# A denser schedule of row selections by matrix product in both graph layers, with a shorter gather lead

A Trainium2 kernel in raw Bass, reviewed for correctness before it was run.

## The reference

~~~python
import numpy as np
import jax
import jax.numpy as jnp
def _softmax(x, axis=-1):
    return jax.nn.softmax(x, axis=axis)
def _gelu(x):
    return jax.nn.gelu(x, approximate=True)
def _silu(x):
    return jax.nn.silu(x)
def _sigmoid(x):
    return jax.nn.sigmoid(x)
def _layernorm(x, axis=-1, eps=1e-05):
    m = jnp.mean(x, axis=axis, keepdims=True)
    v = jnp.var(x, axis=axis, keepdims=True)
    return (x - m) / jnp.sqrt(v + eps)
def _scatter_add(tgt, idx, src, axis=0):
    return tgt.at[idx].add(src)
def _segment_sum(src, seg, n):
    return jax.ops.segment_sum(src, seg, n)
kernel_name = 'mk_gnn_resnorm_d2_gnn_r8_4248de'
def setup_inputs(seed: int=0):
    np.random.seed(seed)
    _w = jnp.asarray
    def _rec_inputs():
        import jax
        import jax.numpy as jnp
        _gk = jax.random.key(seed)
        x = -0.0001006 + 1 * jax.random.normal(jax.random.fold_in(_gk, 1), (12500, 48), jnp.float32)
        src = jax.random.randint(jax.random.fold_in(_gk, 2), (200000,), 0, 12500, jnp.int32)
        dst = jax.random.randint(jax.random.fold_in(_gk, 3), (200000,), 0, 12500, jnp.int32)
        _o = jnp.argsort(dst, stable=True)
        src = src[_o]
        dst = dst[_o]
        edge_attr_32 = 0.000189758 + 1.00013 * jax.random.normal(jax.random.fold_in(_gk, 12), (200000, 32), jnp.float32)
        edge_attr_48 = -4.21973e-05 + 0.999841 * jax.random.normal(jax.random.fold_in(_gk, 13), (200000, 48), jnp.float32)
        return (x, src, dst, edge_attr_32, edge_attr_48)
    x, src, dst, edge_attr_32, edge_attr_48 = _rec_inputs()
    def _L0_gnn_setup():
        import jax, jax.numpy as jnp
        import numpy as np
        N_NODES = 12500
        key = jax.random.key(seed)
        k1, k2, k3, k4, k5, k6 = jax.random.split(key, 6)
        node_dim, edge_dim, hidden = (48, 32, 128)
        E = 200000
        x = jax.random.normal(k1, (N_NODES, node_dim), dtype=jnp.float32)
        edge_index = jax.random.randint(k2, (2, E), 0, N_NODES, dtype=jnp.int64)
        edge_attr = jax.random.normal(k3, (E, edge_dim), dtype=jnp.float32)
        in_dim = 2 * node_dim + edge_dim
        s1 = 1.0 / np.sqrt(in_dim)
        s2 = 1.0 / np.sqrt(hidden)
        W1 = jax.random.uniform(k4, (in_dim, hidden), minval=-s1, maxval=s1, dtype=jnp.float32)
        b1 = jax.random.uniform(k5, (hidden,), minval=-s1, maxval=s1, dtype=jnp.float32)
        W2 = jax.random.uniform(k6, (hidden, node_dim), minval=-s2, maxval=s2, dtype=jnp.float32)
        b2 = jnp.zeros((node_dim,), dtype=jnp.float32)
        return {'x': x, 'edge_index': edge_index, 'edge_attr': edge_attr, 'W1': W1, 'b1': b1, 'W2': W2, 'b2': b2}
    _L0_gnn_all = _L0_gnn_setup()
    _L0_gnn_in = {k: v for k, v in _L0_gnn_all.items() if k in ('W1', 'b1', 'W2', 'b2')}
    del _L0_gnn_all
    def _L1_gnn_setup():
        import jax, jax.numpy as jnp
        import numpy as np
        N_NODES = 12500
        N_EDGES = 200000
        D_FEAT = 48
        key = jax.random.key(seed)
        k1, k2, k3, k4 = jax.random.split(key, 4)
        node_feat = jax.random.normal(k1, (N_NODES, D_FEAT), dtype=jnp.float32)
        edge_feat = jax.random.normal(k2, (N_EDGES, D_FEAT), dtype=jnp.float32)
        src = jax.random.randint(k3, (N_EDGES,), 0, N_NODES, dtype=jnp.int32)
        dst = jax.random.randint(k4, (N_EDGES,), 0, N_NODES, dtype=jnp.int32)
        eps = jnp.zeros((1,), dtype=jnp.float32)
        return {'node_feat': node_feat, 'edge_feat': edge_feat, 'src': src, 'dst': dst, 'eps': eps}
    _L1_gnn_all = _L1_gnn_setup()
    _L1_gnn_in = {k: v for k, v in _L1_gnn_all.items() if k in ('eps',)}
    del _L1_gnn_all
    return {'x': x, 'src': src, 'dst': dst, 'edge_attr_32': edge_attr_32, 'edge_attr_48': edge_attr_48, 'L0_gnn_W1': _L0_gnn_in['W1'], 'L0_gnn_b1': _L0_gnn_in['b1'], 'L0_gnn_W2': _L0_gnn_in['W2'], 'L0_gnn_b2': _L0_gnn_in['b2'], 'L1_gnn_eps': _L1_gnn_in['eps']}
def reference(x, src, dst, edge_attr_32, edge_attr_48, L0_gnn_W1, L0_gnn_b1, L0_gnn_W2, L0_gnn_b2, L1_gnn_eps):
    import jax
    import jax.numpy as jnp
    def _L0_gnn_ref(x, edge_index, edge_attr, W1, b1, W2, b2):
        import jax, jax.numpy as jnp
        import numpy as np
        N_NODES = 12500
        src, dst = (edge_index[0], edge_index[1])
        x_i = x[dst]
        x_j = x[src]
        tmp = jnp.concatenate([x_i, x_j, edge_attr], axis=1)
        h = jax.nn.relu(tmp @ W1 + b1)
        msg = h @ W2 + b2
        out = jax.ops.segment_sum(msg, dst, num_segments=N_NODES)
        return out
    def _L1_gnn_ref(node_feat, edge_feat, src, dst, eps):
        import jax, jax.numpy as jnp
        import numpy as np
        N_NODES = 12500
        N_EDGES = 200000
        D_FEAT = 48
        m = jax.nn.relu(node_feat[src] + edge_feat)
        neigh = jax.ops.segment_sum(m, dst, num_segments=N_NODES)
        return (1.0 + eps[0]) * node_feat + neigh
    edge_index = jnp.stack([src, dst])
    x = _layernorm(x + _L0_gnn_ref(x, edge_index, edge_attr_32, L0_gnn_W1, L0_gnn_b1, L0_gnn_W2, L0_gnn_b2), axis=-1)
    x = _layernorm(x + _L1_gnn_ref(x, edge_attr_48, src, dst, L1_gnn_eps), axis=-1)
    return x
_drawn_inputs = setup_inputs
def setup_inputs(seed=0):
    import zlib
    import numpy as np
    out = dict(_drawn_inputs(seed))
    spreads = {'L0_gnn_b2': (0.0, 0.1)}
    factors = {}
    for name, (base, spread) in spreads.items():
        noise = np.random.default_rng([zlib.crc32(name.encode()), seed]).standard_normal(out[name].shape)
        drawn = base * np.exp(spread * noise) if base else spread * noise
        out[name] = jnp.asarray(drawn.astype(out[name].dtype))
    for name, factor in factors.items():
        out[name] = (out[name] * factor).astype(out[name].dtype)
    return out
~~~

## The kernel before

This version passed the check below.

Parts that the change does not touch are left out, as marked.

~~~python
import math
from contextlib import ExitStack
import concourse.bass as bass
from concourse import mybir
F32 = mybir.dt.float32
F32R = mybir.dt.float32r
I32 = mybir.dt.int32
U32 = mybir.dt.uint32
ALU = mybir.AluOpType
ACT = mybir.ActivationFunctionType
AX = mybir.AxisListType
N = 12500
D = 48
DE = 32
H = 128
E = 200000
P = 128
TILES = 4
GE = P * TILES
UNROLL = 4
WIN = 48
GROUPS = -(-E // GE)
ITERS = -(-GROUPS // UNROLL)
LAST = GROUPS - 1 - (ITERS - 1) * UNROLL
SLOTS = ITERS * UNROLL
EPAD = SLOTS * GE
HALVES = SLOTS // 2
CHUNKS = 10
CN = N // CHUNKS
CB = 10
NP = CN // CB
PAIRS = SLOTS // 2
PARTS = 2
RING = 8
TALL = P // 2
HB = CB // 2
PIECES = 2 * CHUNKS
EARLY = CHUNKS - 1
NORM_ITER = ITERS - 1 - 2 * EARLY
ACCW = P * ITERS
XROWS = N + 1
TROWS = -(-(XROWS + P) // P) * P
NORM_EPS = 1e-5
PLACED = 3
BANKS = 4
SPLIT_X = 8
FIRST_PICK, LAST_PICK = SPLIT_X + PIECES // 2 + 1, 2 * (ITERS - 4)
SPLIT_X1 = LAST_PICK + 2
LAST_HALVES = ((EARLY - 1, 1), (EARLY, 1))
ROUND = 1.5 * 2 ** 23
FIRST = 4
LISTED, SPLITS = 4, 4
SRC_AT = PIECES * HB * D - SLOTS * TILES
def plan(rates, last_group):
    picks, units, done, begun = [], {}, 0, None
    for s, rate in rates:
        units[s] = []
        for n in range(math.ceil(done), math.ceil(done + rate)):
            at, end = s + (n - done) / rate, s + (n + 1 - done) / rate
            if n % CHUNKS == 0:
                begun = at
            units[s].append((n // CHUNKS, n % CHUNKS))
            if n % CHUNKS == CHUNKS - 1:
                select = math.ceil(end - 0.38)
                picks.append((select + 1, math.floor(begun - 1.9), select))
        done += rate
    kept = [p for p in picks if p[0] <= last_group]
    return kept, {s: [(q, c) for q, c in u if q < len(kept)] for s, u in units.items()}
def plan_pairs(first, last):
    picks, units = [], {}
    for begin in range(first, last, 2):
        for end in (begin + 1,):
            q, each = len(picks), CHUNKS // (end - begin + 1)
            for step in range(begin, end + 1):
                units[step] = [(q, (step - begin) * each + c) for c in range(each)]
            picks.append((2 * (end + 2) + 1, begin - 1, end + 1))
    return picks, units
AHEAD = 2
PLAN0, PRODUCTS0 = plan_pairs(FIRST_PICK, LAST_PICK)
PICK0_OF = {group: q for q, (group, _, _) in enumerate(PLAN0)}
PLAN, PRODUCTS = plan([(s, 10 if s < 0 else 7 if s < UNROLL * NORM_ITER else 6) for s in range(-AHEAD, GROUPS)], GROUPS - 1)
PICK_OF = {group: q for q, (group, _, _) in enumerate(PLAN)}
assert len(PICK_OF) == len(PLAN) and UNROLL * LISTED <= SLOTS and SLOTS % SPLITS == 0
assert CHUNKS * NP * CB == N and NP <= P and ACCW >= N and ITERS <= P and CB * D <= GE and WIN + D + DE == P
assert TROWS // P * D <= ACCW and UNROLL * GE <= SRC_AT
assert all(HB * D * (i - NORM_ITER + 1) <= SRC_AT + UNROLL * TILES * i for i in range(NORM_ITER, ITERS))
def build(nc, x, xT, src_tiles, dst_tiles, dst_groups, e32, e48, w1, w2, b1, b2, eps, ident, iota, center, normed,
          src_rows, src_columns, places, earlier, spare, out):
    ctx = ExitStack()
    with ctx:
        def sb(name, shape, dt=F32):
            return ctx.enter_context(nc.sbuf_tensor(name, shape, dt))
        def pb(name, shape, dt=F32):
            return ctx.enter_context(nc.psum_tensor(name, shape, dt))
        def sem(name):
            return ctx.enter_context(nc.semaphore(name))
        def sems(name, n):
            return [sem(f"{name}{k}") for k in range(n)]
        rows_dram = nc.dram_tensor("rows_dram", (SLOTS, P), F32, kind="Internal").ap()
        x1_dram = nc.dram_tensor("x1_dram", (N, D), F32, kind="Internal").ap()
        table = [nc.dram_tensor(f"table{n}_dram", (TROWS, D), F32, kind="Internal").ap() for n in range(2)]
        ident_sb = sb("ident_sb", [P, P])
        iota_sb = sb("iota_sb", [P, WIN])
        center_sb = sb("center_sb", [TALL + D, D])
        w1_dst = sb("w1_dst", [D, H])
        w2_sb = sb("w2_sb", [H, D])
        b1_sb = sb("b1_sb", [H, 1])
        b2_sb = sb("b2_sb", [P, D])
        res_scale = sb("res_scale", [P, 1])
        norm_eps = sb("norm_eps", [P, 1])
        root_eps = sb("root_eps", [P, 1])
        zeros = sb("zeros", [D, 1])
        ones = sb("ones", [ITERS, P])
        low = sb("low", [ITERS, UNROLL])
        high = sb("high", [ITERS, UNROLL])
        base = sb("base", [ITERS, UNROLL])
        wide = sb("wide", [ITERS, UNROLL])
        normed_sb = sb("normed_sb", [ITERS, 1])
        late = sb("late", [ITERS, UNROLL])
        base_row = sb("base_row", [1, SLOTS], I32)
        n_wide = sb("n_wide", [1, 1])
        n_wide_i = sb("n_wide_i", [1, 1], I32)
        rel = sb("rel", [P, SLOTS, TILES])
        dst_t = rel[:, :, :].rearrange("p g t -> p (g t)").bitcast(I32)
        idx = sb("idx", [P, 2, TILES], U32)
        edge = sb("edge", [P, RING, TILES, P])
        e48_sb = sb("e48_sb", [P, UNROLL, TILES, D])
        x_win = sb("x_win", [D, UNROLL, TALL])
        w_edge = sb("w_edge", [P, UNROLL, H])
        edgeT = sb("edgeT", [P, UNROLL, GE])
        hT = sb("hT", [H, 2, GE])
        pre1 = sb("pre1", [P, UNROLL, TILES, D])
        msg = sb("msg", [P, UNROLL, TILES, D])
        places_sb = sb("places_sb", [NP, CHUNKS])
        at_place = sb("at_place", [NP, PLACED, CHUNKS, P], F32R)
        place_row = sb("place_row", [NP, PLACED, P])
# ... lines 137 to 209 left out
        N_CONST = 16
        def layer_sems(n):
            per_slot = {"edges": RING // 2, "window": UNROLL, "rows": RING, "row": PLACED}
            counts = ("onehot", "awin", "stat", "trans", "edgeT", "pre", "h", "msgp", "sum", "msg", "seg", "acc",
                      "parts", "zeroed", "places", "ten", "picked", "staged", "nodes",
                      "resid", "square", "var", "std", "rstd", "norm")
            return {**{w: sems(f"s{n}_{w}", k) for w, k in per_slot.items()}, **{w: sem(f"s{n}_{w}") for w in counts}}
        def general_sems(n):
            counts = ("zeroed", "table", "idx", "edges", "dst", "rows", "trans", "edgeT", "pre", "h", "msgp", "sum",
                      "msg", "row", "same", "merged", "addend", "added", "step")
            return {w: sem(f"g{n}_{w}") for w in counts}
        S0, S1 = layer_sems(0), layer_sems(1)
# ... lines 222 to 235 left out
        def chunk_of(i):
            late = i - NORM_ITER
            return divmod(late, 2) if 0 <= late < 2 * EARLY else None
        def layer(body, tail):
            for g in range(GROUPS + tail):
                i, u = divmod(g, UNROLL)
                body(i, u, chunk_of(i), chunk_of(i - 1))
# ... lines 243 to 245 left out
        def pair(p):
            return [g for g in (2 * p, 2 * p + 1) if p >= 0 and g < GROUPS]
        def wait_for(eng, s, g):
            if g >= 0:
                eng.wait_ge(s, g + 1)
        def piece_at(p, back):
            if p - back == 2 * ITERS - 5:
                return EARLY - 1, 1
            late = (p - back) // 2 - NORM_ITER
            return divmod(late, 2) if (p - back) % 2 == 0 and 0 <= late < 2 * EARLY - 1 else None
        def is_group(i, u):
            return 0 <= i * UNROLL + u < GROUPS
        def number(piece, after=0):
            return piece[0] * 2 + (piece[1] + after)
        def gathered(S, g):
            return TILES - 1 if g in (PICK_OF if S is S1 else PICK0_OF) else TILES
        def landed(S, g):
            return 16 * sum(gathered(S, k) for k in range(g % RING, g + 1, RING))
        def turns(q):
            return q // PLACED + 1
        def groups_of(i):
            return range(LAST + 1 if last_iteration(i) else UNROLL)
        def first_iteration(i):
            return isinstance(i, int) and i == 0
# ... lines 270 to 288 left out
        def nodes_in_psum(piece):
            bank = ps_early if piece in LAST_HALVES else ps_nodes
            return bank[0:NP, 0:HB * D].unsqueeze(1)
        def chunks_of(nodes):
# ... lines 293 to 302 left out
        def _(sp):
# ... lines 304 to 306 left out
            def load_e48(done, half, slot):
                sp.dma_start(e48_sb[:, slot:slot + 2, :, :].rearrange("p g t f -> p (g t f)"),
                             e48[bass.ds(half, 1), :, :].rearrange("a p n -> (a p) n")).then_inc(done, 16)
            first = FIRST * UNROLL * TILES
            sp.dma_start(src_all[:, 0:first], src_tiles[:, 0:first]).then_inc(s_first_src, 16)
            sp.dma_start(dst_g, dst_groups).then_inc(s_dst_g, 16)
            sp.dma_start(dst_t, dst_tiles).then_inc(s_dst_t, 16)
# ... lines 314 to 318 left out
            def load_rows(steps):
                for q, (group, find, _) in enumerate(PLAN):
                    if find in steps:
                        load_row(S1, q, group)
            starts = []
            def loads0(p):
                i = p // 2
                if p % 2 == 0:
                    starts[:] = first_nodes(sp, held, "first", i)
                if p == 2 * LISTED + 6:
                    sp.wait_ge(s_rows, 1)
# ... lines 330 to 332 left out
                for q, (group, find, _) in enumerate(PLAN0):
                    if find == p:
                        load_row(S0, q, group)
                wait_for(sp, S0["trans"], 2 * p - RING + 1)
                load_e32(S0["edges"][p % (RING // 2)], p, 2 * p % RING)
                wait_for(sp, S0["awin"], p - 2)
                for g in pair(p):
                    sp.dma_start(x_win[:, g % UNROLL, 0:WIN], xT[:, bass.ds(starts[g % UNROLL], WIN)]).then_inc(S0["window"][g % UNROLL], 16)
                if p in (4, 6):
                    for k in range(CHUNKS // 2 * (p // 2 - 2), CHUNKS // 2 * (p // 2 - 1)):
                        sp.dma_start(chunks_of(feats)[:, k:k + 1], by_node(x[0:N, :])[:, k:k + 1]).then_inc(s_rows_x, 16)
                stored = i - NORM_ITER - 6
                if p % 2 == 1 and stored >= 0 and stored % 2 == 0:
                    store_chunk(sp, 0, stored // 2)
            def loads1(i, c):
# ... lines 348 to 352 left out
                if first_iteration(i):
                    for k in range((ITERS - 1 - NORM_ITER - 6) // 2 + 1, CHUNKS):
                        store_chunk(sp, 0, k)
                    load_rows(range(-1, 2))
                if c is not None:
                    store_chunk(sp, 1, c)
            def loads_and_stores():
                for i in range(1, ITERS):
                    stored = i - NORM_ITER - 3
                    loads1(i, stored // 2 if stored >= 0 and stored % 2 == 0 else None)
            def windowed():
                loads0(0)
                loads0(1)
                sp.wait_ge(S0["window"][UNROLL - 1], 16)
                for c in range(CHUNKS):
                    sp.dma_start(by_chunk(acc)[:, bass.ds(c, 1), :], by_chunk(xT)[:, bass.ds(c, 1), :]).then_inc(s_xT, 16)
                first = FIRST * UNROLL * TILES
                sp.dma_start(src_all[:, first:], src_tiles[:, first:]).then_inc(s_src, 16)
                for p in range(2, HALVES):
                    loads0(p)
                sp.wait_ge(S0["places"], len(PLAN0))
                load_rows(range(-UNROLL, -1))
                loads1(0, None)
                loads_and_stores()
                store_chunk(sp, 1, EARLY - 1)
                store_chunk(sp, 1, EARLY)
                sp.wait_ge(s_x1, 16 * CHUNKS)
                sp.wait_ge(s_out, 16 * CHUNKS)
            def general_layer(G, n):
                def loads(h):
                    wait_count(sp, G["added"], h, 32 * TILES, 0)
                    sp.dma_start(idx[:, 0:2, :].rearrange("p g t -> p (g t)"),
                                 src_tiles[:, bass.ds(h * 2 * TILES, 2 * TILES)]).then_inc(G["idx"], 16)
                    (load_e48 if n else load_e32)(G["edges"], h, 0)
                sp.wait_ge(G["zeroed"], 1)
                sp.dma_start(table[n].rearrange("(p r) f -> p (r f)", p=P), zero_table).then_inc(G["table"], 16)
                peeled(sp, loads, HALVES)
                sp.wait_ge(G["added"], 16 * TILES * SLOTS)
                sp.wait_ge(G["table"], 16)
                sp.dma_start(chunks_of(resid), by_node(table[n][0:N, :])).then_inc(G["table"], 16)
            def general():
                for u in range(UNROLL):
                    sp.wait_ge(S0["rows"][u], 16 * TILES)
                sp.dma_start(chunks_of(feats), by_node(x[0:N, :])).then_inc(s_x, 16)
                sp.wait_ge(s_rel, 1)
                sp.dma_start(dst_t, dst_tiles).then_inc(s_dst_again, 16)
                general_layer(G0, 0)
                for c in range(CHUNKS):
                    store_chunk(sp, 0, c)
                sp.wait_ge(s_x1, 16 * CHUNKS)
                general_layer(G1, 1)
                for c in range(CHUNKS):
                    store_chunk(sp, 1, c)
                sp.wait_ge(s_out, 16 * CHUNKS)
            by_width(sp, general, windowed)
        @block.gpsimd
        def _(pool):
            def gather(cols, rows_of, index, done):
                pool.indirect_dma_start(out=cols, out_offset=None, in_=rows_of,
                                        in_offset=bass.IndirectOffsetOnAxis(ap=index, axis=0)).then_inc(done, 16)
            def src_of(i, u, t):
                return src_all[:, (i * UNROLL + u) * TILES + t:(i * UNROLL + u) * TILES + t + 1]
            def gathers(S, rows_of, read, i):
                for u in groups_of(i):
                    g = i * UNROLL + u
                    wait_for(pool, S[read], g - RING)
                    pool.sem_inc(s_passed, 1)
                    for t in range(gathered(S, g)):
                        gather(edge[:, g % RING, t, D:2 * D], rows_of, src_of(i, u, t), S["rows"][g % RING])
            pool.wait_ge(s_first_src, 16)
            gathers(S0, x, "trans", 0)
            def windowed():
                def others(S, rows_of, read):
                    for i in range(1, ITERS):
                        if S is S0 and i == FIRST:
                            pool.wait_ge(s_src, 16)
                        gathers(S, rows_of, read, i)
                others(S0, x, "trans")
                pool.wait_ge(s_x1, 16 * CHUNKS)
                gathers(S1, x1_dram, "sum", 0)
                others(S1, x1_dram, "sum")
            def general_layer(G, n):
                def steps(h):
                    for u in range(2):
                        pool.wait_ge(G["idx"], h * 16 + 16)
                        wait_count(pool, G["dst"], h, 2, u + 1)
                        pool.sem_inc(s_passed, 1)
                        for t in range(TILES):
                            gather(edge[:, u, t, D:2 * D], x1_dram if n else x, idx[:, u, t:t + 1], G["rows"])
                            if n == 0:
                                gather(edge[:, u, t, 0:D], x, dst_idx[:, t:t + 1], G["rows"])
                        for t in range(TILES):
                            wait_count(pool, G["addend"], h, 2 * TILES, u * TILES + t + 1)
                            pool.sem_inc(s_passed, 1)
                            pool.indirect_dma_start(out=table[n], in_=addend[:, :], in_offset=None, compute_op=ALU.add,
                                                    out_offset=bass.IndirectOffsetOnAxis(ap=target[:, :], axis=0),
                                                    ).then_inc(G["added"], 16)
                pool.wait_ge(G["table"], 16)
                peeled(pool, steps, HALVES)
            def general():
                for u in range(UNROLL):
                    pool.wait_ge(S0["rows"][u], 16 * TILES)
                general_layer(G0, 0)
                pool.wait_ge(s_x1, 16 * CHUNKS)
                general_layer(G1, 1)
            by_width(pool, general, windowed)
        @block.scalar
        def _(act):
            act.dma_start(ident_sb[:, :], ident).then_inc(s_ident, 16)
            act.dma_start(normed_sb[:, :], normed).then_inc(s_normed, 16)
            for dst, src in ((iota_sb[:, :], iota), (w1_dst[:, :], w1[0:D, :]), (w2_sb[:, :], w2), (b1_sb[:, :], b1),
                             (places_sb[:, :], places), (b2_sb[:, :], b2.to_broadcast([P, D])), (res_scale[:, :], eps.to_broadcast([P, 1])),
                             (center_sb[0:D, :], center), (center_sb[TALL:TALL + D, :], center), (w_full[:, :], w1), (earlier_sb[:, :], earlier),
                             (spare_sb[:, :], spare)):
                act.dma_start(dst, src).then_inc(s_const, 16)
            for u in range(UNROLL):
                act.dma_start(w_edge[D:P, u, :], w1[D:P, :]).then_inc(s_const, 16)
            act.wait_ge(s_const, 16 * N_CONST)
            def squares(S, slot, centred):
                nc.scalar.activation(square[:, slot:slot + 1, :], centred, ACT.Square).then_inc(S["square"], 1)
            def deviations(S, c):
                act.wait_ge(S["var"], number(c, 1))
                nc.scalar.activation(one(std, c), one(var, c), ACT.Sqrt, bias=norm_eps[0:NP, :], scale=1.0 / D).then_inc(S["std"], 1)
            def squares_of_sums(n, S, c):
                act.wait_ge(S["resid" if n else "nodes"], number(c, 1))
                squares(S, c[1], one(resid, c) if n else nodes_in_psum(c))
            def stage(S, i, c):
                act.wait_ge(S["acc"], i * UNROLL)
# ... lines 481 to 508 left out
            def windowed():
                for n, S in ((0, S0), (1, S1)):
                    if n == 0:
                        layer_by_pairs(steps0)
                        act.wait_ge(S0["msg"], GROUPS)
                        nc.scalar.activation(ps_iota, iota_sb[:, :], ACT.Copy).then_inc(s_iota, 1)
                    else:
                        layer(steps1, 0)
                    for h in range(2):
# ... lines 518 to 549 left out
        def _(pe):
# ... lines 551 to 558 left out
            def sum_messages(S, g):
# ... lines 560 to 562 left out
                for t in range(TILES):
                    last = nc.tensor.matmul(ps_s[g % 2], lhsT=msg[:, g % UNROLL, t, :], rhs=edge[:, g % RING, t, 0:WIN],
                                            start=(t == 0), stop=(t == TILES - 1))
                last.then_inc(S["seg"], 1)
            def output_layer(g):
                wait_for(pe, S0["h"], g)
                for t in range(TILES):
                    last = nc.tensor.matmul(ps_m[:, g % 2, t, :], lhsT=hT[:, g % 2, t * P:(t + 1) * P], rhs=w2_sb[:, :],
                                            start=True, stop=True)
                last.then_inc(S0["msgp"], 1)
            def turn_places():
                n = SLOTS // SPLITS
                pe.wait_ge(s_listed, 1)
                for k in range(SPLITS):
                    last = nc.tensor.transpose(ps_rows[:, k * P:(k + 1) * P], col_place[:, k * n:(k + 1) * n], ident_sb[:, :])
                last.then_inc(s_turned, 1)
            def transposes(g):
                pe.wait_ge(S0["rows"][g % RING], landed(S0, g))
                for t in range(TILES):
                    if t == 1:
                        pe.wait_ge(S0["window"][g % UNROLL], 16 * (g // UNROLL) + 16)
                    last = nc.tensor.transpose(ps_t[g % 2][:, t * P:(t + 1) * P], edge[:, g % RING, t, :], ident_sb[:, :])
                last.then_inc(S0["trans"], 1)
            def edges_there(p):
                pe.wait_ge(S0["edges"][p % (RING // 2)], 16 * (p // (RING // 2)) + 16)
            def steps0(p):
                if pair(p):
# ... lines 590 to 594 left out
                    for g in pair(p):
                        transposes(g)
                    wait_for(pe, *((S0["stat"], 2 * p - 1) if p < 4 else (S0["acc"], 2 * p - 7)))
                    first = 2 * p % UNROLL
                    nc.tensor.matmul(ps_as[:, 0:H], lhsT=x_win[:, first:first + 2, :].rearrange("d g n -> d (g n)"), rhs=w1_dst[:, :],
                                     start=True, stop=True).then_inc(S0["awin"], 1)
                else:
                    wait_for(pe, S0["acc"], 2 * p - 7)
                for g in pair(p - 3):
# ... lines 604 to 624 left out
                if c is not None:
                    pe.wait_ge(S0["staged"], c[0] + 1)
                    if c == (EARLY - 1, 1):
                        pe.wait_ge(S0["picked"], 2 * len(PLAN0))
                    elif c != (0, 0):
                        pe.wait_ge(S0["norm"], number(c))
                    to_nodes(S0, staged, c)
            def steps1(i, u, c, before):
# ... lines 633 to 636 left out
                if before is not None and u == 0:
                    pe.wait_ge(S1["staged"], before[0] + 1)
                    to_nodes(S1, staged, before)
                pick_rows(S1, PRODUCTS.get(i * UNROLL + u, ()), ps_picked)
            def pick_rows(S, products, banks):
                for q, c in products:
# ... lines 643 to 646 left out
                    for part in range(PARTS):
                        last = nc.tensor.matmul(banks[q % len(banks)], lhsT=at_place[:, q % PLACED, c, :], rhs=x1_parts[:, c, part, :],
                                                start=(c == 0 and part == 0), stop=(c == CHUNKS - 1 and part == PARTS - 1))
                    if c == CHUNKS - 1:
                        last.then_inc(S["ten"], 1)
            def to_nodes(S, sums, c):
                for k in range(HB):
                    first = c[1] * HB + k
                    last = nc.tensor.matmul(nodes_in_psum(c)[:, 0, k * D:(k + 1) * D], lhsT=sums[:, first:first + (NP - 1) * CB + 1:CB],
                                            rhs=center_sb[0:D, :] if c[0] == EARLY else center_sb[TALL:TALL + D, :], start=True, stop=True)
                last.then_inc(S["nodes"], 1)
            def last_to_nodes(S):
                pe.wait_ge(S["acc"], GROUPS)
                for h in range(2):
                    pe.wait_ge(S["resid" if S is S1 else "norm"], 2 * EARLY - 1 + h)
                    to_nodes(S, acc[0:D, EARLY * CN:N], (EARLY, h))
            def windowed():
                layer_by_pairs(steps0)
                last_to_nodes(S0)
                pe.wait_ge(S0["parts"], 2 * PARTS * PIECES)
                for step in range(-AHEAD, 0):
                    pick_rows(S1, PRODUCTS[step], ps_picked)
                layer(steps1, 2)
                last_to_nodes(S1)
# ... lines 671 to 680 left out
            def general_steps0(h):
                for u in range(2):
                    pe.wait_ge(G0["edges"], h * 16 + 16)
                    wait_count(pe, G0["rows"], h, 64 * TILES, (u + 1) * 32 * TILES)
                    for t in range(TILES):
                        last = nc.tensor.transpose(ps_t[0][:, t * P:(t + 1) * P], edge[:, u, t, :], ident_sb[:, :])
                    last.then_inc(G0["trans"], 1)
                    wait_count(pe, G0["edgeT"], h, 2, u + 1)
                    nc.tensor.matmul(ps_h[0][:, :], lhsT=w_full[:, :], rhs=edgeT[:, 0, :], start=True, stop=True).then_inc(G0["pre"], 1)
                    wait_count(pe, G0["h"], h, 2, u + 1)
                    for t in range(TILES):
                        last = nc.tensor.matmul(ps_m[:, 0, t, :], lhsT=hT[:, 0, t * P:(t + 1) * P], rhs=w2_sb[:, :], start=True, stop=True)
                    last.then_inc(G0["msgp"], 1)
                    merge_tiles(G0, h, u)
            def general_steps1(h):
# ... lines 696 to 703 left out
        def _(dve):
# ... lines 705 to 739 left out
            link(nc.vector.tensor_scalar(res_scale[:, :], res_scale[:, :], 2.0, None, ALU.add))
            def list_places(step):
                places = col_place[:, 0:SLOTS]
                src_col = src_all.rearrange("p (g t) -> p g t", t=TILES)[:, :, TILES - 1]
                if step == 0:
                    dve.wait_ge(s_first_src, 16)
                    dve.wait_ge(s_src, 16)
                    link(nc.vector.tensor_scalar(places, src_col, 1.0 / CB, 0.5 / CB - 0.5, ALU.mult, ALU.add))
                elif step == 1:
                    link(nc.vector.tensor_scalar(places, places, ROUND, None, ALU.add))
                elif step == 2:
                    link(nc.vector.tensor_scalar(col_rest[:, :], places, -ROUND, -float(CB), ALU.add, ALU.mult))
                else:
                    nc.vector.tensor_tensor(col_rest[:, :], col_rest[:, :], src_col, ALU.add).then_inc(s_listed, 1)
            def onehots(S, g, numbers):
                nc.vector.tensor_tensor(edge[:, g % RING, :, 0:WIN], numbers.unsqueeze(1).to_broadcast([P, TILES, WIN]),
                                        rel[:, g:g + 1, :].rearrange("p g t -> p (g t)").unsqueeze(2)
                                        .to_broadcast([P, TILES, WIN]), ALU.is_equal).then_inc(S["onehot"], 1)
            starts, held = [], []
            def accumulate(S, g):
                if g % UNROLL == 0:
                    starts[:] = first_nodes(dve, held, S["acc"].name, g // UNROLL)
                first = starts[g % UNROLL]
                if S is S1 or g % 2 == 1:
                    wait_for(dve, S["acc"], g - 1)
                if S is S1:
                    wait_for(dve, S["seg"], g)
                nc.vector.tensor_tensor(acc[0:D, bass.ds(first, WIN)], acc[0:D, bass.ds(first, WIN)], ps_s[g % 2], ALU.add).then_inc(S["acc"], 1)
            def add_b2(done, slot):
                nc.vector.tensor_tensor(msg[:, slot, :, :], ps_m[:, slot % 2, :, :], b2_sb[:, :].unsqueeze(1).to_broadcast([P, TILES, D]),
# ... lines 770 to 778 left out
            def place_windows(p):
                if not pair(p - 3):
                    wait_for(dve, S0["awin"], p)
                for g in pair(p):
                    nc.vector.tensor_copy(w_edge[0:WIN, g % UNROLL, :], ps_a[g % 2]).then_inc(S0["stat"], 1)
            def zero_sums(read, c, pieces=1):
                dve.wait_ge(read, c * pieces + pieces)
                nc.vector.tensor_copy(by_chunk(acc)[:, bass.ds(c, 1), :], zeros[:, :].unsqueeze(1).to_broadcast([D, 1, CN])).then_inc(S0["zeroed"], 1)
            def steps0(p):
                for q, (_, _, select) in enumerate(PLAN0):
                    if select == p:
                        select_rows(S0, PLAN0, q, [ps_early])
                if p == 3:
# ... lines 792 to 798 left out
                if 2 * LISTED <= p < 2 * LISTED + 2:
                    for step in range(2):
                        list_places(2 * (p - 2 * LISTED) + step)
                for g in pair(p + 1):
                    onehots(S0, g, iota_sb[:, :])
# ... lines 804 to 815 left out
                for m in range(2 * EARLY):
                    if p == (2 * ITERS + 1 if m == 2 * EARLY - 1 else max(SPLIT_X1 + m // 3, 2 * (NORM_ITER + m) + 6)):
                        split(divmod(m, 2), PIECES)
            def find_places(S, q):
                dve.wait_ge(S["row"][q % PLACED], 16 * turns(q))
                nc.vector.tensor_tensor(at_place[:, q % PLACED, :, :], place_row[:, q % PLACED, :].unsqueeze(1).to_broadcast([NP, CHUNKS, P]),
                                        ps_places.unsqueeze(2).to_broadcast([NP, CHUNKS, P]), ALU.is_equal).then_inc(S["places"], 1)
            def select_rows(S, picks, q, banks):
                group = picks[q][0]
                if q > 0:
                    dve.wait_ge(S["picked"], 2 * q)
                dve.wait_ge(S["ten"], q + 1)
                nc.vector.scalar_tensor_tensor(picked[:, :, :].rearrange("p f k -> p k f"),
                                               iota_sb[:, 0:CB].unsqueeze(2).to_broadcast([P, CB, D]),
                                               col_rest[:, group:group + 1], banks[q % len(banks)].rearrange("p (k f) -> p k f", f=D),
                                               ALU.is_equal, ALU.mult).then_inc(S["picked"], 1)
                dve.wait_ge(S["picked"], 2 * q + 1)
                nc.vector.tensor_reduce(edge[:, group % RING, TILES - 1, D:2 * D], picked[:, :, :], AX.X, ALU.add).then_inc(S["picked"], 1)
            def picks_of_step(step):
                for q, (_, _, select) in enumerate(PLAN):
                    if select == step:
                        select_rows(S1, PLAN, q, ps_picked)
                for q, (_, find, _) in enumerate(PLAN):
                    if find == step:
                        find_places(S1, q)
            def steps1(i, u, c, before):
                if is_group(i, u):
# ... lines 843 to 846 left out
                    g = i * UNROLL + u
                    dve.wait_ge(S1["rows"][g % RING], landed(S1, g))
                    nc.vector.tensor_tensor(pre1[:, u, :, :], edge[:, g % RING, :, D:2 * D], e48_sb[:, u, :, :], ALU.add).then_inc(S1["sum"], 1)
                if is_group(i, u + 1):
                    onehots(S1, i * UNROLL + u + 1, ps_iota)
# ... lines 852 to 917 left out
            def general_layer(G, S, n, link):
                per_half = [0]
                def steps(h):
                    count = [0]
                    def step(ins):
                        count[0] += 1
                        ins.then_inc(G["step"], 1)
                        wait_count(dve, G["step"], h, per_half[0], count[0])
                    for u in range(2):
                        dst_of = dst_t[:, bass.ds(h * (2 * TILES) + u * TILES, TILES)]
                        if n == 0:
                            step(nc.vector.tensor_scalar(dst_idx[:, :], dst_of, 0.0, None, ALU.add))
                        nc.vector.tensor_scalar(dst_f[:, :], dst_of, 0.0, None, ALU.add).then_inc(G["dst"], 1)
                        if n == 0:
                            wait_count(dve, G["msgp"], h, 2, u + 1)
                            add_b2(G["msg"], 0)
                        else:
                            dve.wait_ge(G["edges"], h * 16 + 16)
                            wait_count(dve, G["rows"], h, 32 * TILES, (u + 1) * 16 * TILES)
                            nc.vector.tensor_tensor(pre1[:, 0, :, :], edge[:, u, :, D:2 * D], e48_sb[:, u, :, :], ALU.add).then_inc(G["sum"], 1)
                        for t in range(TILES):
# ... lines 939 to 942 left out
                            wait_count(dve, G["same"], h, 2 * TILES, m + 1)
                            step(nc.vector.tensor_tensor(same_earlier[:, :], same[:, :], earlier_sb[:, :], ALU.mult))
                            step(nc.vector.tensor_reduce(n_earlier[:, :], same_earlier[:, :], AX.X, ALU.add))
                            step(nc.vector.tensor_tensor(to_spare[:, :], spare_sb[:, :], dst_f[:, t:t + 1], ALU.subtract))
                            step(nc.vector.scalar_tensor_tensor(to_spare[:, :], n_earlier[:, :], 0.0, to_spare[:, :], ALU.is_gt, ALU.mult))
                            wait_count(dve, G["added"], h, 32 * TILES, 16 * m)
                            step(nc.vector.tensor_tensor(target[:, :], to_spare[:, :], dst_f[:, t:t + 1], ALU.add))
                            wait_count(dve, G["merged"], h, 2 * TILES, m + 1)
                            nc.vector.tensor_copy(addend[:, :], ps_merged).then_inc(G["addend"], 1)
                    per_half[0] = count[0]
                def center(c):
                    r, f, m = one(resid, c), one(feats, c), one(mean, c)
                    if n == 0:
                        link(nc.vector.tensor_tensor(r, r, f, ALU.add))
                    else:
                        link(nc.vector.scalar_tensor_tensor(r, f, res_scale[0:NP, :], r, ALU.mult, ALU.add))
                    link(nc.vector.tensor_reduce(flat(m), as_nodes(r), AX.X, ALU.add))
# ... lines 960 to 964 left out
                for m in range(PIECES + 1):
# ... lines 966 to 968 left out
                    if m >= 1:
                        last = divmod(m - 1, 2)
                        divide(S, last, in_resid(last), resid if n else feats)
            def general():
                link = linked(s_general)
# ... lines 974 to 980 left out
def kernel(**inputs):
# ... lines 982 to 998 left out
    arrays = {
# ... lines 1000 to 1012 left out
        "iota": np.tile(np.arange(WIN, dtype=np.float32), (P, 1)),
        "center": (np.eye(D) - 1.0 / D).astype(np.float32),
        "normed": (np.clip((np.arange(ITERS) - NORM_ITER) // 2 + 1, 0, EARLY) * np.float32(CN)).astype(np.float32).reshape(ITERS, 1),
        "src_rows": padded_rows(np.ascontiguousarray(picked_src.T), PAIRS + 1, 0),
        "src_columns": picked_src,
# ... lines 1018 to 1022 left out
    args = [nc.dram_tensor(k, a.shape, mybir.dt.from_np(a.dtype), kind="ExternalInput").ap() for k, a in arrays.items()]
    out = nc.dram_tensor("out", (N, D), F32, kind="ExternalOutput").ap()
# ... lines 1025 to 1027 left out
~~~

## The change

The kernel already fetches the last tile of some edge groups by one-hot matrix products over on-chip node features instead of an indirect gather. This version does so far more often: every pair step in layer 0 from `FIRST_PICK` up to, not including, `LAST_PICK` yields one selected group, and layer 1 runs nine, then eight, chunk products per step where it ran seven, then six. The find step of layer 1 moves to fit the faster cadence over the three `at_place` slots. The gather queue now runs at most six groups ahead of its reader, so that fewer gathers are outstanding.

~~~diff
--- before.py
+++ after.py
@@ -61,25 +61,23 @@
                 begun = at
             units[s].append((n // CHUNKS, n % CHUNKS))
             if n % CHUNKS == CHUNKS - 1:
                 select = math.ceil(end - 0.38)
-                picks.append((select + 1, math.floor(begun - 1.9), select))
+                picks.append((select + 1, math.floor(begun - 1.5), select))
         done += rate
     kept = [p for p in picks if p[0] <= last_group]
     return kept, {s: [(q, c) for q, c in u if q < len(kept)] for s, u in units.items()}
 def plan_pairs(first, last):
     picks, units = [], {}
-    for begin in range(first, last, 2):
-        for end in (begin + 1,):
-            q, each = len(picks), CHUNKS // (end - begin + 1)
-            for step in range(begin, end + 1):
-                units[step] = [(q, (step - begin) * each + c) for c in range(each)]
-            picks.append((2 * (end + 2) + 1, begin - 1, end + 1))
+    for step in range(first, last):
+        units[step] = [(len(picks), c) for c in range(CHUNKS)]
+        picks.append((2 * (step + 2) + 1, step - 1, step + 1))
     return picks, units
 AHEAD = 2
+LEAD = 6
 PLAN0, PRODUCTS0 = plan_pairs(FIRST_PICK, LAST_PICK)
 PICK0_OF = {group: q for q, (group, _, _) in enumerate(PLAN0)}
-PLAN, PRODUCTS = plan([(s, 10 if s < 0 else 7 if s < UNROLL * NORM_ITER else 6) for s in range(-AHEAD, GROUPS)], GROUPS - 1)
+PLAN, PRODUCTS = plan([(s, 10 if s < 0 else 9 if s < UNROLL * NORM_ITER else 8) for s in range(-AHEAD, GROUPS)], GROUPS - 1)
 PICK_OF = {group: q for q, (group, _, _) in enumerate(PLAN)}
 assert len(PICK_OF) == len(PLAN) and UNROLL * LISTED <= SLOTS and SLOTS % SPLITS == 0
 assert CHUNKS * NP * CB == N and NP <= P and ACCW >= N and ITERS <= P and CB * D <= GE and WIN + D + DE == P
 assert TROWS // P * D <= ACCW and UNROLL * GE <= SRC_AT
@@ -414,9 +412,9 @@
                 return src_all[:, (i * UNROLL + u) * TILES + t:(i * UNROLL + u) * TILES + t + 1]
             def gathers(S, rows_of, read, i):
                 for u in groups_of(i):
                     g = i * UNROLL + u
-                    wait_for(pool, S[read], g - RING)
+                    wait_for(pool, S[read], g - LEAD)
                     pool.sem_inc(s_passed, 1)
                     for t in range(gathered(S, g)):
                         gather(edge[:, g % RING, t, D:2 * D], rows_of, src_of(i, u, t), S["rows"][g % RING])
             pool.wait_ge(s_first_src, 16)
~~~

## The check

The check is the build for the chip, then a run in the instruction-level simulator with its race detector on. The run must end, and the outputs must be finite and agree with the reference within bounds. The ways it can end:

A. it passes
B. a data race: two accesses to the same memory (SBUF, PSUM or DRAM) that nothing orders, a PSUM bank conflict among them
C. a semaphore race: a wait that different increments can meet, or an increment or clear that is not ordered with a wait and can change what the wait sees
D. deadlock or hang: instructions wait on each other for ever, whether the build finds the cycle, the simulator stops, or the run times out
E. NaN or inf turns up in an output or on the way
F. wrong values: finite, but they differ from the reference by more than the check allows
G. a read of memory that was never written or still holds another tile's data, or an access out of bounds
H. the build refuses the kernel: no space, an operand or instruction that the hardware rules do not allow, or a check of the builder such as low-precision accumulation
I. the chip stops the program with an error

## The review, before the run

Constants: GROUPS = 391, ITERS = 98, NORM_ITER = 79, FIRST_PICK = 19, LAST_PICK = 188, PLACED = 3, RING = 8. Layer 0 goes from 85 to 169 picks.

**`at_place` reuse (the riskiest place).** `find_places` waits only for its row, not for the PE to finish with pick q-3. Safety rests on DVE having run `select_rows(q-3)` first, which waits `S["ten"]` for that pick.
- Layer 0: find(q) is at p = 18+q and select(q') at p = 20+q'. When find(q) runs, select(q-2) is at the top of the same step, so `ten` >= q-1 and pick q-3 is closed.
- Layer 1: let B = s+f be the end of pick q-3. Select is ceil(B-0.38). At rate 9, find(q) = floor(B + 20/9 - 1.5) = floor(B+0.72). For f = 1/9 and 2/9 both give s. For f = 3/9, find is s+1 and select is s. For f >= 4/9 both give s+1. `picks_of_step` selects before it finds, so equality is enough. The old 1.9 would have failed at f = 4/9.
- At rate 8, find is floor(B+1.0), which is safe.
- Start: (group, find, select) = (0,-4,-1), (1,-3,0), (2,-2,1), (3,-1,2), (4,0,3), (6,1,5). Finds 3, 4 and 5 sit exactly on selects 0, 1 and 2.
- Around s = 316: begun 316.75 gives find 315 against select 315; 318.0 gives 316 against 316; 319.25 gives 317 against 317.

**`place_row` and the `row` semaphores.** The body of `load_row` is not shown. If it waits for `places` of q-3, each slot has one load in flight and `16 * turns(q)` is unambiguous. In layer 0 that wait now reaches DVE step p-3 instead of p-6. SP already waits `S0["awin"]` at p-2, so this adds no new lag. Before layer 1, `sp.wait_ge(S0["places"], len(PLAN0))` follows the new length. The visible SP ranges cover finds -4..-2 and -1..1. Finds three picks apart differ by at least three steps, so a load for find 4i+1 depends on a find no later than 4i-2, whose `e48` belongs to the previous iteration.

**Product bank.** Layer 0 has the single bank `[ps_early]`. Products of q+1 run in PE step p and select q is first in DVE step p. The old plan had the same relation on odd p; now every p has it. `select_rows` waits `ten`; the reverse wait is in hidden `pick_rows` lines and depends only on q. In layer 1, same-step selects and picks starting inside a step both existed before.

**Deadlock by parity.** Layer-0 normalisation pieces come mostly every second step, so the new waits on even p deserve the least trust. A cycle needs DVE step d to wait for `to_nodes` of PE step d+1. `to_nodes` ends PE `steps0`, and selects open DVE `steps0`, so pieces at the same or an earlier PE step are reachable. Hidden lines leave some doubt.

**`edge` tile 3.** A select at p writes group 2p+3, as before; its old reader is the transpose of group 2p-5 at PE step p-3. In layer 1 the group is still select+1. Groups are distinct because ends are at least one step apart, and the assertion on `PICK_OF` checks that.

**Gathers.** `wait_for(pool, S[read], g - LEAD)` is stricter than g-8, so the slot is certainly free. Transposes of groups 2p and 2p+1 need gathers that wait for groups 2p-6 and 2p-5, three pair steps earlier; `sum` in layer 1 is likewise six groups back. No cycle. `gathered` and `landed` read the same dictionaries, so the three-tile count of 48 matches on both sides.

**`x1_parts`.** The last layer-0 product is at step 187, its select at 188, and the next split starts at 190. The first split of x ends at step 17, before step 19 now reads all ten chunks. `S0["picked"]` is awaited with `2 * len(PLAN0)`, now 338, reached at step 188, before the late halves use `ps_early`.

**Numerics and space.** The same exact one-hot selection and two-part split serve more rows. No shape or allocation changes.

Chances: A 79, B 7, C 2, D 7, E 1, F 2, G 1, H 1, I 0.
Forecast: A

## The result

The version passed the check. It also gave the right result on a Trainium2 chip.

## An earlier try

An earlier version of this change failed with a data race:

~~~text
RaceCondition: Single-core race (core 0)
WRITE(at_place) without proper synchronization with prior op READ(at_place) which is PE instruction #8895, but this WRITE is only synchronized with PE instructions through #8893.
Prior Instruction I-28551 :  PE Matmult out=[dt.float32@ps_h1_set:[[512, 128], [1, 480]]] in=[dt.float32r@x1_parts_set+6240:[[9600, 125], [1, 480]], dt.float32r@at_place_set+3328:[[3840, 125], [1, 128]]] start_tensor_calc=False stop_tensor_calc=False tile_size=(128, 128) tile_position=(0, 0) 
Current Instruction I-44760 : DVE TensorTensor wait:S[s1_row2]>=48 out=[dt.float32r@at_place_set+2560:[[3840, 125], [1, 1280]]] in=[dt.float32@place_row_set+256:[[384, 125], [0, 10], [1, 128]], dt.float32@ps_out_set+384:[[394, 125], [1, 10], [0, 128]]] op=AluOpType.is_equal  update:S[s1_places]++1
~~~

From that version to this one:

~~~diff
--- before.py
+++ after.py
@@ -56,19 +56,19 @@
     for s, rate in rates:
         units[s] = []
         for n in range(math.ceil(done), math.ceil(done + rate)):
             at, end = s + (n - done) / rate, s + (n + 1 - done) / rate
             if n % CHUNKS == 0:
                 begun = at
             units[s].append((n // CHUNKS, n % CHUNKS))
             if n % CHUNKS == CHUNKS - 1:
                 select = math.ceil(end - 0.38)
-                picks.append((select + 1, math.floor(begun - 1.9), select))
+                picks.append((select + 1, math.floor(begun - 1.5), select))
         done += rate
     kept = [p for p in picks if p[0] <= last_group]
     return kept, {s: [(q, c) for q, c in u if q < len(kept)] for s, u in units.items()}
 def plan_pairs(first, last):
     picks, units = [], {}
     for step in range(first, last):
         units[step] = [(len(picks), c) for c in range(CHUNKS)]
         picks.append((2 * (step + 2) + 1, step - 1, step + 1))
     return picks, units
~~~

## Which parts matter

Each of these was run through the same check:

- the change without its part at lines 65 to 65 (from `picks.append((select + 1, math.floor(begun - 1.9), select))`) of the kernel before: failed with a data race ("RaceCondition: Single-core race (core 0) / WRITE(at_place) without proper synchronization with prior op READ(at_place) which is PE instruction #8895, but this WRITE is only synchronized with PE instructions through #8893. / Prior Instruction I-28551 :  PE Matmult out=[dt.float32@ps_h1_set:[[512, 128], [1, 480]]] in=[dt.float32r@x1_parts_set+6240:[[9600, 125], [1, 480]], dt.float32r@at_place_set+3328:[[3840, 125], [1, 128]]] start_tensor_calc=False stop_tensor_calc=False tile_size=(128, 128) tile_position=(0, 0) ")
- the change without its part at lines 418 to 418 (from `wait_for(pool, S[read], g - RING)`) of the kernel before: passed the check

## Why

**The slot that decides.** `at_place` has three slots, picked by `q % PLACED`. DVE writes one in `find_places`, and PE reads it in `pick_rows`. `find_places` waits only for `S["row"][q % PLACED]`, which does not show that PE has finished with pick q-3. What keeps the write of pick q behind the reads of pick q-3 is DVE program order: `select_rows` for q-3 waits `dve.wait_ge(S["ten"], q + 1)` with q-3 as its q, an increment attached to the last product of that pick. So find(q) must not come before select(q-3) on DVE. At an equal step it is safe, because `picks_of_step` runs all selects before all finds.

**Where the offset matters.** At rate 9, let pick q-3 end at B = s + f. Then select(q-3) = ceil(B - 0.38), and pick q begins at B + 20/9.
- With `math.floor(begun - 1.5)` the find is floor(B + 0.72). It is never before the select, for any ninth.
- With `1.9` the find is floor(B + 0.32). For f = 4/9, 5/9 and 6/9 it stays at s while the select is at s+1.

**The first failure, counted.** Steps -2 and -1 make ten products each, and steps 0 to 315 make nine. Step 3 therefore makes products 47..55 and step 4 makes 56..64. Pick 5 holds products 50..59, so it ends at 4.444 and is selected at step 5. Pick 8 begins at 6.667. With 1.9 its find is floor(4.77) = 4, one step before that select. With 1.5 it is floor(5.17) = 5, after the select of the same step.

The tool text agrees. `S[s1_row2]>=48` is turn 3 of slot 2, which is pick 8. The prior read, `at_place_set+3328`, lies 768 past the slot's start at 2560, which is chunk 6 of pick 5. Chunk 6 is product 56, the first that step 4 makes.

**The runs.** The earlier try differs only in this offset and raced. The change without this part raced with the same message. So the higher rate and the new offset belong together. At the old rate 7 the find was floor(B + 0.957), and no seventh puts it before the select, so 1.9 was enough there. At rate 8 both offsets hold by the same arithmetic.

**Layer 0.** By the plan, find(q) is at step 18+q and select(q-3) at 17+q. The DVE call of the layer-0 finds is in left-out lines; if it uses that step, the same DVE order holds with a pick on every step. No run separates this denser plan from the rest of the change.

**Gathers.** `wait_for(pool, S[read], g - LEAD)` waits for a later reader than the one that frees ring slot g - 8, so it cannot weaken the order. The change without this part passed, so it is not needed for this check.

**The start of layer 1.** The first finds are -4, -3, -2, -1, 0 and 1. `load_rows(range(-UNROLL, -1))` covers -4..-2 and `load_rows(range(-1, 2))` covers -1..1, so no row is left unloaded there.

**Not settled.** The body of `load_row`, the waits in `pick_rows` before its products, and part of `steps0` are left out. The order on `place_row` and on the single bank `[ps_early]` is shown only by the pass. The denser layer-0 plan with the old layer-1 rates was not run.

## On a chip

This version also gave the right result on a Trainium2 chip, so the simulator pass left nothing that showed up in that run. The PSUM page of the Trainium skill says that two engines on one bank and quadrant at the same time raise an error and can return wrong data, so denser use of the pick banks was one point for a chip to test. Nothing shown says how many chip runs were made, or whether the racing version gives wrong values on a chip.

## The review in hindsight

The forecast was right, and the deciding step was the right one. The review named `at_place` reuse as the riskiest place and saw that `find_places` has no wait on PE. It reduced safety to select(q-3) coming no later than find(q), and checked every ninth. Its sentence "The old 1.9 would have failed at f = 4/9" states the cause of the earlier try's race; pick 5 ends at 4.444, which is that fraction. It could have added that 5/9 and 6/9 fail too.

It also noted that "`picks_of_step` selects before it finds, so equality is enough", which closes the exact ties at the start and around step 316.

One doubt was left open: after proving the tightest place, it said that the new waits on even p "deserve the least trust". That doubt rested on left-out lines and was not worked out with numbers. No run isolates those waits; the one sensitive spot that the runs show is `at_place`.

## What to carry to other kernels

When a schedule is made denser, recompute every reuse distance that rests on program order alone: for each slot, compare the step of the new write with the step at which the same engine waits for the old reader's last increment, over every fraction the rate can produce. An offset that is safe at one rate can fail at another for only some fractions; here, with 1.9, the comparisons for picks 3 to 7 all hold, and pick 8 is the first to fail. Where the margin is an exact tie, read the order inside the step: here selects run before finds, and that is what makes the tie safe.
